# A change to a kernel

A Trainium2 kernel in Tile. Each change is traced through the code before it is run; then its result is given, and at the end why.

## The inputs

From the reference program:

~~~python
kernel_name = 'mk_sandwich_d2_jaxref_r8_bb7b89'
~~~

The reference program's inputs, by name, type and shape:

~~~text
L0_attn_hidden_states: float32 [4, 512, 256]
L0_attn_in_proj_w: float32 [4640, 256]
L0_attn_z_bias: float32 [256]
L0_attn_conv_w: float32 [4352, 4]
L0_attn_conv_b: float32 [4352]
L0_attn_D: float32 [32]
L0_attn_out_proj_w: float32 [256, 256]
L0_attn_norm1_w: float32 [256]
L0_attn_norm2_w: float32 [256]
L0_attn_gate_w: float32 [1024, 256]
L0_attn_up_w: float32 [1024, 256]
L0_attn_down_w: float32 [256, 1024]
L0_ffn_w_router: float32 [256, 8]
L0_ffn_w_fc: float32 [8, 256, 256]
L0_ffn_w_proj: float32 [8, 256, 256]
L1_attn_in_proj_w: float32 [512, 256]
L1_attn_gate_proj_w: float32 [512, 256]
L1_attn_out_proj_w: float32 [256, 512]
L1_attn_conv_weight: float32 [512, 4]
L1_attn_conv_bias: float32 [512]
L1_attn_dt_w: float32 [8, 64]
L1_attn_dt_b: float32 [8]
L1_attn_A_log: float32 [8, 64]
L1_attn_B: float32 [8, 64]
L1_attn_C: float32 [8, 64]
L1_attn_D: float32 [8, 64]
L1_ffn_gate: float32 [8, 256]
L1_ffn_expert_bias: float32 [8]
L1_ffn_w1: float32 [8, 128, 256]
L1_ffn_w2: float32 [8, 256, 128]
L1_ffn_w3: float32 [8, 128, 256]
L1_ffn_shared_w1: float32 [128, 256]
L1_ffn_shared_w2: float32 [256, 128]
L1_ffn_shared_w3: float32 [128, 256]
~~~

## The kernel

This version passes the check below. Parts that the changes do not touch are left out, as marked.

~~~python
from contextlib import ExitStack
import concourse.bass as bass
import concourse.tile as tile
from concourse import mybir
from concourse.masks import make_identity
from concourse._compat import with_exitstack
F32 = mybir.dt.float32
BF16 = mybir.dt.bfloat16
AF = mybir.ActivationFunctionType
ALU = mybir.AluOpType
AX = mybir.AxisListType
PSUM = bass.MemoryType.PSUM
B, L, DM = 4, 512, 256
P = 128
NC = L // P
NH = 32
NG = 8
EPS = 1e-5
COLS = [
    ("norm1", 2), ("norm2", 2), ("zb", 2), ("cw", 34 * 4), ("cb", 34), ("D0", 2),
    ("cw1", 16), ("cb1", 4), ("alog", 4), ("B1", 4), ("C1", 4), ("D1", 4),
]
# ... lines 23 to 26 left out
NCOL = _o
# ... lines 28 to 55 left out
):
    nc = tc.nc
    V, S, G, T = nc.vector, nc.scalar, nc.gpsimd, nc.tensor
    base = ctx.enter_context(tc.tile_pool(name="base", bufs=1))
    small = ctx.enter_context(tc.tile_pool(name="small", bufs=2))
    banks = [None]
    held = {"pj": 2, "df": 1, "cb": 1, "yA": 1, "yB": 1, "acc": 2, "a": 3, "b": 3}
    def ps(tag, n=1):
        bufs = held[tag]
        return banks[0].tile([P, n * 512], F32, tag=tag, name=f"ps_{tag}", bufs=bufs)
    xs = []
    for b in range(B):
        xt = base.tile([P, NC, DM], F32, tag=f"x{b}", name=f"x{b}")
        xs.append(xt)
    nc.sync.dma_start(out=xs[0], in_=x_in[0].rearrange("(c p) d -> p c d", p=P))
    col = base.tile([P, NCOL], F32, tag="col", name="col")
    nc.sync.dma_start(out=col, in_=cols)
    def cv(name, i=0):
        return col[:, OFF[name] + i : OFF[name] + i + 1]
    ident = base.tile([P, P], F32, tag="ident", name="ident")
    make_identity(nc, ident)
    nhalf = base.tile([P, NC], F32, tag="nhalf", name="nhalf")
    G.memset(nhalf, -0.5)
    rev = base.tile([P, 8], F32, tag="rev", name="rev")
    for i in range(8):
        G.memset(rev[:, i : i + 1], float(8 - i))
    def stats(src, s=""):
        st = small.tile([P, NC, 6], F32, tag="st" + s, name="st")
        mv = small.tile([P, NC, 2], F32, tag="mv" + s, name="mv")
        for c in range(NC):
            V.bn_stats(st[:, c, :], src[c] if isinstance(src, list) else src[:, c, :])
            V.bn_aggr(mv[:, c, :], st[:, c, :])
        return mv
    def rsqrt(src, tag):
        ve = small.tile([P, NC], F32, tag=tag + "e", name=tag + "e")
        V.tensor_scalar_add(ve, src, EPS)
        r = small.tile([P, NC], F32, tag=tag, name=tag)
        G.tensor_tensor(r, ve, nhalf, ALU.pow)
        return r
    def norm_to(dst, src, mv, r, c):
        V.tensor_scalar(dst, src, mv[:, c, 0:1], r[:, c : c + 1], ALU.subtract, ALU.mult)
    def transposed(dst, tiles, scale=None, bank="pj"):
        for k in range(2):
            p = ps(bank)
            for c in range(NC):
                T.transpose(p[:, c * P : (c + 1) * P], tiles[c][:, k * P : (k + 1) * P], ident)
            if scale is None:
                S.copy(dst[:, k, :], p)
            else:
                S.activation(dst[:, k, :], p, AF.Copy, scale=scale(k))
    def layernorm_T(xT, b, s):
        mv = stats(xs[b], s)
        r = rsqrt(mv[:, :, 1], "rs" + s)
        xn = h1s[b]
        for c in range(NC):
            norm_to(xn[:, c, :], xs[b][:, c, :], mv, r, c)
        transposed(xT, [xn[:, c, :] for c in range(NC)], None, s)
    taken = [None] * B
    def add_layernorm(b, parts, s, last=False):
        mv = stats(parts, s)
        r = rsqrt(mv[:, :, 1], "rs" + s)
        off = small.tile([P, NC], F32, tag=f"off{b}", name="off")
        V.tensor_tensor(off, mv[:, :, 0], r, ALU.mult)
        if taken[b] is not None:
            V.tensor_tensor(off, off, taken[b], ALU.add)
        taken[b] = off
        for c in range(NC):
            x = xs[b][:, c, :]
            V.scalar_tensor_tensor(x, parts[c], r[:, c : c + 1], x, ALU.mult, ALU.add)
            if last:
                V.tensor_scalar(x, x, off[:, c : c + 1], None, ALU.subtract)
    def quarters(banks2):
        return [banks2[c // 2][:, (c % 2) * DM : (c % 2 + 1) * DM] for c in range(NC)]
    def conv(dst, p, w, bias):
        S.activation(dst, p, AF.Identity, bias=bias, scale=w(3))
        for s in (1, 2, 3):
            V.scalar_tensor_tensor(dst[:, s:], p[:, : L - s], w(3 - s), dst[:, s:], ALU.mult, ALU.add)
    def log1p_exp(pool, z_ps, shape, tag, bias=None):
        e = pool.tile(shape, F32, tag=tag + "e", name=tag + "e", bufs=1)
# ... lines 135 to 138 left out
        S.activation(e, e, AF.Exp, scale=-1.0)
        u = pool.tile(shape, F32, tag=tag + "u", name=tag + "u", bufs=1)
# ... lines 141 to 145 left out
    def top1(l, pool, tag):
        shape = [P, NC, 8]
        m = pool.tile([P, NC], F32, tag=tag + "m", name=tag + "m")
        V.tensor_reduce(m, l, AX.X, ALU.max)
        r = pool.tile(shape, F32, tag=tag + "r", name=tag + "r")
        V.tensor_tensor(r, l, m.unsqueeze(2).to_broadcast(shape), ALU.is_equal)
        V.tensor_tensor(r, r, rev.unsqueeze(1).to_broadcast(shape), ALU.mult)
        q = pool.tile([P, NC], F32, tag=tag + "q", name=tag + "q")
        V.tensor_reduce(q, r, AX.X, ALU.max)
        V.tensor_tensor(r, r, q.unsqueeze(2).to_broadcast(shape), ALU.is_equal)
        return m, r
    def top2(l, pool):
        m1, o1 = top1(l, pool, "ta")
        l2 = pool.tile([P, NC, 8], F32, tag="tl", name="tl")
        V.scalar_tensor_tensor(l2, o1, -3e38, l, ALU.mult, ALU.add)
        m2, o2 = top1(l2, pool, "tb")
        return m1, o1, m2, o2
    def router(xT, w, bank):
        p = ps(bank)
        lg = p[:, : NC * 8].rearrange("p (c e) -> p c e", e=8)
        for c in range(NC):
            for k in range(2):
                T.matmul(lg[:, c, :], xT[:, k, c * P : (c + 1) * P], w[:, k, :], start=(k == 0), stop=(k == 1))
        return lg
    def weights_T(wt, bank):
        p = ps(bank)
        for c in range(NC):
            T.transpose(p[:8, c * P : (c + 1) * P], wt[:, c, :], ident)
        wT = wk.tile([8, L], F32, tag="wT" if bank == "a" else "sqe", name="wT", bufs=1)
        S.copy(wT, p[:8, :])
        return kept(wT, "wD" + bank)
    def kept(rows8, tag):
        d = dram.tile([8, L], F32, tag=tag, name=tag)
        nc.sync.dma_start(out=d, in_=rows8)
        return d
    def on_all(d, e, tag, bufs):
        t = wk.tile([P, L], F32, tag=tag, name=tag, bufs=bufs)
        nc.sync.dma_start(out=t, in_=d[e : e + 1, :].to_broadcast([P, L]))
        return t
    def rows(pt):
        return pt.rearrange("p (c d) -> p c d", d=DM)
    wst = ctx.enter_context(tc.tile_pool(name="wst", bufs=1))
    h1s = [base.tile([P, NC, DM], F32, tag=f"h{b}", name=f"h{b}") for b in range(B)]
    with ExitStack() as c1:
        w0 = c1.enter_context(tc.tile_pool(name="w0", bufs=1))
        wk = c1.enter_context(tc.tile_pool(name="wk0", bufs=1))
        banks[0] = c1.enter_context(tc.tile_pool(name="psum0", bufs=1, space=PSUM))
        win = w0.tile([P, 2, 4640], F32, tag="win", name="win")
        def load_win(a, z):
            nc.sync.dma_start(out=win[:, :, a:z], in_=w_in[:, :, a:z])
        load_win(0, 512)
        load_win(4608, 4640)
        for b in range(1, B):
            nc.scalar.dma_start(out=xs[b], in_=x_in[b].rearrange("(c p) d -> p c d", p=P))
        for g in range(NG):
            load_win(512 + g * 256, 768 + g * 256)
            load_win(2560 + g * 256, 2816 + g * 256)
        wo = w0.tile([P, 2, DM], F32, tag="wo", name="wo")
        nc.sync.dma_start(out=wo, in_=w_out)
        tri_u = w0.tile([P, P], F32, tag="tri_u", name="tri_u")
        G.memset(tri_u, 1.0)
        G.affine_select(out=tri_u, in_=tri_u, compare_op=ALU.is_ge, fill=0.0, base=0,
                        pattern=[[1, P]], channel_multiplier=-1)
        tri_s = w0.tile([P, P], F32, tag="tri_s", name="tri_s")
# ... lines 210 to 212 left out
        ones = w0.tile([P, P], F32, tag="ones", name="ones")
        G.memset(ones, 1.0)
        bdm = w0.tile([P, 4, 8], F32, tag="bdm", name="bdm")
# ... lines 216 to 219 left out
        pen = w0.tile([P, P], F32, tag="pen", name="pen")
        G.memset(pen, 1.0)
        part = w0.tile([P, 2], F32, tag="part", name="part")
# ... lines 223 to 234 left out
        named = w0.tile([P, 16], F32, tag="named", name="named")
# ... lines 236 to 241 left out
        for k in range(2):
            z = w0.tile([P, 8, P], BF16, tag=f"St{k}", name=f"St{k}")
# ... lines 244 to 246 left out
        alP = w0.tile([P, NC, P], F32, tag="alP", name="alP")
# ... lines 248 to 254 left out
        selE = w0.tile([P, 2, P], BF16, tag="selE", name="selE")
# ... lines 256 to 264 left out
        for k in range(2):
            z = w0.tile([P, NC, 4, 4, 32], F32, tag=f"xz{k}", name=f"xz{k}")
            G.memset(z, 0.0)
            xz.append(z)
        Hz = []
        for m in range(4):
            z = w0.tile([P, 3, 4, 32], F32, tag=f"Hz{m}", name=f"Hz{m}")
            G.memset(z, 0.0)
            Hz.append(z)
        eA = []
        for k in range(2):
            z = w0.tile([P, 4, 4, 8, 3], F32, tag=f"eA{k}", name=f"eA{k}")
            G.memset(z, 0.0)
            eA.append(z)
        def proj(uT, col0, n=P):
            p = ps("pj")
            for k in range(2):
                T.matmul(p[:n, :], win[:, k, col0 : col0 + n], uT[:, k, :], start=(k == 0), stop=(k == 1))
            return p
        class Batch:
            pass
        def second(t, k):
            for o in (0, 64):
                for i in range(3):
                    r0 = o + i * 16 + k * 8
                    for c in range(NC):
                        r = o + 48 + i * NC + c
                        nc.sync.dma_start(out=St[k][r : r + 1, :, :], in_=t.Mv[r0 : r0 + 8, c * P : (c + 1) * P])
            for c in (1, 2):
                G.tensor_copy(eA[k][:, :, :, :, c].rearrange("p m q d -> p q m d"),
                              t.ee[:, 2, c, k * 16 : (k + 1) * 16].rearrange("p (q m) -> p q m", m=4)
                              .unsqueeze(3).to_broadcast([P, 4, 4, 8]))
            p = proj(t.uT, 256 + k * P)
            xcT = wk.tile([P, L], F32, tag="xcT", name="xcT", bufs=3)
            conv(xcT, p, lambda i: cv("cw", k * 4 + i), cv("cb", k))
            t.xcT.append(xcT)
            yield
            p = ps("pj")
            for c in range(NC):
                T.transpose(p[:, c * P : (c + 1) * P], xcT[:, c * P : (c + 1) * P], ident)
            xd = wk.tile([P, 3, 16, 8], F32, tag="xd", name="xd", bufs=2)
            V.tensor_tensor(xd, p[:, : 3 * P].rearrange("p (c h e) -> p c h e", h=16, e=8),
                            t.ee[:, 1, 0:3, k * 16 : (k + 1) * 16].unsqueeze(3).to_broadcast([P, 3, 16, 8]), ALU.mult)
            t.xd.append(xd)
            for m in range(4):
                S.copy(xz[k][:, :, :, m, m * 8 : (m + 1) * 8].rearrange("p c q d -> p (c q) d"),
                       p.rearrange("p (a m d) -> p a m d", m=4, d=8)[:, :, m, :])
            yield
        def first(t):
# ... lines 314 to 316 left out
            q = small.tile([P, NC], F32, tag="q", name="q")
# ... lines 318 to 322 left out
            for c in range(NC):
                u = wk.tile([P, DM], F32, tag="u", name="u", bufs=4)
                norm_to(u, x[:, c, :], mv, r2, c)
                us.append(u)
            yield
            uT = wk.tile([P, 2, L], F32, tag="uT", name="uT", bufs=2)
            transposed(uT, us, lambda k: cv("norm1", k))
            t.uT = uT
            for c in range(NC):
                norm_to(h0[:, c, :], x[:, c, :], mv, r, c)
            yield
            p = ps("pj")
            for c in range(NC):
                for k in range(2):
                    T.matmul(p[:, c * NH : (c + 1) * NH], uT[:, k, c * P : (c + 1) * P], win[:, k, 4608:4640],
                             start=(k == 0), stop=(k == 1))
            dt = wk.tile([P, NC * NH], F32, tag="dt", name="dt", bufs=1)
            V.tensor_copy(dt, p[:, : NC * NH])
            yield
            l1p = log1p_exp(wk, dt, [P, NC * NH], "sp")
            al = wk.tile([P, NC, NH], F32, tag="al", name="al", bufs=1)
            alf = al.rearrange("p c h -> p (c h)")
# ... lines 345 to 351 left out
            yield
            t.zT = []
            for k in range(2):
                zT = wk.tile([P, L], F32, tag="zT", name="zT", bufs=3)
                S.activation(zT, proj(uT, k * P), AF.Silu, bias=cv("zb", k))
                t.zT.append(zT)
            yield
            p = ps("pj")
            for i, m in enumerate((tri_u, tri_s, ones)):
                T.matmul(p[:, i * P : (i + 1) * P], m, alf, start=True, stop=True)
            ee = wk.tile([P, 3, NC, NH], F32, tag="ee", name="ee", bufs=1)
            S.activation(ee.rearrange("p a c h -> p (a c h)"), p[:, : 3 * P], AF.Exp)
            t.ee = ee
            yield
            p = ps("pj")
            for c in range(NC):
                T.matmul(p[:, c * P : (c + 1) * P], alP[:, c, :], tri_u, start=True, stop=True)
            rest = wk.tile([P, L], F32, tag="rest", name="rest", bufs=1)
            hi = wk.tile([P, L], BF16, tag="hi", name="hi", bufs=2)
            V.tensor_copy(hi, p)
            V.scalar_tensor_tensor(rest, hi, part[:, 0:1], p, ALU.mult, ALU.add)
            hi = wk.tile([P, L], BF16, tag="hi", name="hi2", bufs=2)
            V.tensor_copy(hi, rest)
            Mv = wk.tile([P, L], BF16, tag="Mv", name="Mv", bufs=2)
# ... lines 376 to 379 left out
            for k in range(2):
                p = ps("pj")
                T.matmul(p, selE[:, k, :], Mv, start=True, stop=True)
                ebT = wk.tile([P, L], F32, tag="ebT", name="ebT", bufs=3)
                S.activation(ebT, p, AF.Exp)
                t.ebT.append(ebT)
                yield
            t.xcT, t.xd = [], []
            yield from second(t, 0)
        def load_pair(uT, pr):
            BT = wk.tile([P, L], F32, tag="BT", name="BT", bufs=4)
            m = 2 + pr
            conv(BT, proj(uT, 512 + pr * P), lambda t: cv("cw", m * 4 + t), cv("cb", m))
            CT = wk.tile([P, L], F32, tag="CT", name="CT", bufs=4)
            m2 = 18 + pr
            conv(CT, proj(uT, 2560 + pr * P), lambda t: cv("cw", m2 * 4 + t), cv("cb", m2))
            p = ps("pj")
            for c in range(3):
                T.transpose(p[:, c * P : (c + 1) * P], BT[:, c * P : (c + 1) * P], ident)
            bt = wk.tile([P, 3, P], F32, tag="bt", name="bt", bufs=3)
            S.copy(bt.rearrange("p c d -> p (c d)"), p[:, : 3 * P])
            return BT, CT, bt
        def scores(t, k, pair, BT, CT):
            df, cb = ps("df", 2), ps("cb", 2)
            for e in range(2):
                T.matmul(df[:, e * L : (e + 1) * L], St[k][e * 64 : e * 64 + 64, pair, :],
                         t.Mv[e * 64 : e * 64 + 64, :], start=True, stop=True)
            for c in range(NC):
                for e in range(2):
                    T.matmul(cb[:, e * L + c * P : e * L + (c + 1) * P],
                             BT[e * 64 : (e + 1) * 64, c * P : (c + 1) * P],
                             CT[e * 64 : (e + 1) * 64, c * P : (c + 1) * P], start=True, stop=True)
            sc = wk.tile([P, 2 * L], F32, tag="sc", name="sc", bufs=3)
            S.activation(sc, df, AF.Exp)
            V.tensor_tensor(sc, sc, cb, ALU.mult)
            scv = sc.rearrange("p (a i) -> p a i", i=P)
            G.affine_select(out=scv, in_=scv, compare_op=ALU.is_ge, fill=0.0, base=0,
                            pattern=[[0, 2 * NC], [1, P]], channel_multiplier=-1)
            return sc
        def states(t, k, m, pairs):
            p = ps("pj")
            for c in range(3):
                for i in range(2):
                    T.matmul(p[:, i * 48 : (i + 1) * 48].rearrange("p (e d c) -> p c e d", d=8, c=3)[:, c],
                             pairs[i][2][:, c, :],
                             t.xd[k][:, c].rearrange("p (i e m) d -> p i e m d", e=2, m=4)[:, i, :, m, :],
                             start=True, stop=True)
            H = wk.tile([P, 4, 8, 3], F32, tag="H", name="H", bufs=2)
            V.tensor_tensor_scan(H.rearrange("p q d c -> p (q d c)"),
                                 eA[k][:, m].rearrange("p q d c -> p (q d c)"), p[:, :96], 0.0, ALU.mult, ALU.add)
            V.tensor_tensor(Hz[m][:, :, :, m * 8 : (m + 1) * 8], H.rearrange("p q d c -> p c q d"),
                            bdm.unsqueeze(1).to_broadcast([P, 3, 4, 8]), ALU.mult)
        def batch(b):
            t = Batch()
            t.b = b
            return t
        t = batch(0)
        for _ in first(t):
            pass
        nxt = [load_pair(t.uT, 0), load_pair(t.uT, 1)]
        order = [(k, m) for k in range(2) for m in range(4)]
        for b in range(B):
            ahead = batch(b + 1) if b + 1 < B else None
            aside = second(t, 1)
            for g, (k, m) in enumerate(order):
                cur = nxt
                if m == 0:
                    yA, yB = ps("yA"), ps("yB")
                scs = [scores(t, k, i * 4 + m, cur[i][0], cur[i][1]) for i in range(2)]
                states(t, k, m, cur)
                next(aside, None)
                if g == 3:
                    for _ in aside:
                        pass
                if g + 1 < NG:
                    nxt = [load_pair(t.uT, 2 * g + 2), load_pair(t.uT, 2 * g + 3)]
                elif ahead:
                    for _ in aside:
                        pass
                    nxt = [load_pair(ahead.uT, 0), load_pair(ahead.uT, 1)]
                for c in range(NC):
                    for q in range(4):
                        T.matmul(yA[q * 32 : (q + 1) * 32, c * P : (c + 1) * P], xz[k][:, c, q, m, :],
                                 scs[q // 2][:, (q % 2) * L + c * P : (q % 2) * L + (c + 1) * P],
                                 start=(m == 0 and c == 0), stop=(m == 3 and c == 3), skip_group_check=True)
                for c in range(1, NC):
                    for q in range(4):
                        T.matmul(yB[q * 32 : (q + 1) * 32, c * P : (c + 1) * P], Hz[m][:, c - 1, q, :],
                                 cur[q // 2][1][:, c * P : (c + 1) * P],
                                 start=(m == 0 and c == 1), stop=(m == 3 and c == 3), skip_group_check=True)
                if m == 3:
                    gT, ebT = t.xcT[k], t.ebT[k]
                    V.scalar_tensor_tensor(gT, gT, cv("D0", k), yA, ALU.mult, ALU.add)
                    V.tensor_tensor(ebT[:, P:], ebT[:, P:], yB[:, P:], ALU.mult)
                    G.tensor_tensor(gT[:, P:], gT[:, P:], ebT[:, P:], ALU.add)
                    G.tensor_tensor(gT, gT, t.zT[k], ALU.mult)
                if g >= 3 and ahead:
                    if g == 3:
                        aside = first(ahead)
                    for _ in range(2):
                        next(aside, None)
            h0 = h1s[b]
            for c2 in range(2):
                p = ps("pj")
                for i in range(2):
                    c = c2 * 2 + i
                    for k in range(2):
                        T.matmul(p[:, i * DM : (i + 1) * DM], t.xcT[k][:, c * P : (c + 1) * P], wo[:, k, :],
                                 start=(k == 0), stop=(k == 1))
                V.tensor_tensor(h0[:, c2 * 2 : c2 * 2 + 2, :], h0[:, c2 * 2 : c2 * 2 + 2, :], rows(p), ALU.add)
            t = ahead
    w2 = ctx.enter_context(tc.tile_pool(name="w2", bufs=1))
    wk = ctx.enter_context(tc.tile_pool(name="wk2", bufs=1))
    dram = ctx.enter_context(tc.tile_pool(name="dram", bufs=2, space=bass.MemoryType.DRAM))
    banks[0] = ctx.enter_context(tc.tile_pool(name="psum", bufs=1, space=PSUM))
    def weight(src, tag, dt=F32):
        t = w2.tile(list(src.shape), dt, tag=tag, name=tag)
        (nc.sync if dt == F32 else nc.gpsimd).dma_start(out=t, in_=src)
        return t
    An = w2.tile([P, 4], F32, tag="An", name="An")
    S.activation(An, col[:, OFF["alog"] : OFF["alog"] + 4], AF.Exp)
    V.tensor_scalar_mul(An, An, -1.0)
    BC = w2.tile([P, 4], F32, tag="BC", name="BC")
    V.tensor_tensor(BC, col[:, OFF["B1"] : OFF["B1"] + 4], col[:, OFF["C1"] : OFF["C1"] + 4], ALU.mult)
    def before_ff(b, got):
        h1 = h1s[b]
        mv = stats(h1, "a")
        q = small.tile([P, NC], F32, tag="q", name="q")
        V.tensor_tensor(q, mv[:, :, 0], mv[:, :, 0], ALU.mult)
        V.tensor_tensor(q, q, mv[:, :, 1], ALU.add)
        r = rsqrt(q, "rsa")
        v = wk.tile([P, NC, DM], F32, tag="v", name="v", bufs=1)
        for c in range(NC):
            V.tensor_scalar_mul(v[:, c, :], h1[:, c, :], r[:, c : c + 1])
        yield 1.0
        vT = wk.tile([P, 2, L], F32, tag="xTa", name="vT", bufs=3)
        transposed(vT, [v[:, c, :] for c in range(NC)], lambda k: cv("norm2", k), "a")
        got.append(vT)
        yield 1.0
    def feed_forward(b, got):
        h1, vT = h1s[b], got[0]
        acc = [ps("acc"), ps("acc")]
        pend = []
        for f in range(9):
            if f < 8:
                we = wst.tile([P, 8, P], F32, tag="we", name="wf", bufs=3)
                nc.sync.dma_start(out=we[:, 0:2, :], in_=w_gate[:, :, f * P : (f + 1) * P])
                nc.sync.dma_start(out=we[:, 2:4, :], in_=w_up[:, :, f * P : (f + 1) * P])
                nc.sync.dma_start(out=we[:, 4:6, :].rearrange("p a c -> p (a c)"), in_=w_down[:, f, :])
                gp, up = ps("a"), ps("a")
                for i, p in enumerate((gp, up)):
                    for k in range(2):
                        T.matmul(p, we[:, i * 2 + k, :], vT[:, k, :], start=(k == 0), stop=(k == 1))
                sg = wk.tile([P, L], F32, tag="s2a", name="sg", bufs=2)
                S.activation(sg, gp, AF.Silu)
                hT = wk.tile([P, L], F32, tag="ha", name="hT", bufs=3)
                V.tensor_tensor(hT, sg, up, ALU.mult)
                pend.append((f, hT, we))
                yield 3.4
            if f > 0:
                i, h, wp = pend.pop(0)
                for c in range(NC):
                    T.matmul(acc[c // 2][:, (c % 2) * DM : (c % 2 + 1) * DM], h[:, c * P : (c + 1) * P],
                             wp[:, 4:6, :].rearrange("p a c -> p (a c)"), start=(i == 0 and c % 2 == 0),
                             stop=(i == 7 and c % 2 == 1), skip_group_check=True)
                yield 1.7
        for c2 in range(2):
            V.tensor_tensor(h1[:, c2 * 2 : c2 * 2 + 2, :], h1[:, c2 * 2 : c2 * 2 + 2, :], rows(acc[c2]), ALU.add)
        add_layernorm(b, [h1[:, c, :] for c in range(NC)], "a")
        yield 1.0
    def route0(b, got):
        xT = wk.tile([P, 2, L], F32, tag="xTa", name="xT0", bufs=3)
        layernorm_T(xT, b, "a")
        yield 1.0
        lg = small.tile([P, NC, 8], F32, tag="lg", name="lg")
        V.tensor_copy(lg, router(xT, wr, "a"))
        m1, o1, m2, o2 = top2(lg, small)
        V.tensor_tensor(m2, m2, m1, ALU.subtract)
        e = small.tile([P, NC], F32, tag="e", name="e")
        S.activation(e, m2, AF.Exp)
        p1 = small.tile([P, NC], F32, tag="p1", name="p1")
        V.tensor_scalar_add(p1, e, 1.0)
        V.reciprocal(p1, p1)
        V.tensor_tensor(e, e, p1, ALU.mult)
        shape = [P, NC, 8]
        V.tensor_tensor(o1, o1, p1.unsqueeze(2).to_broadcast(shape), ALU.mult)
        V.tensor_tensor(o2, o2, e.unsqueeze(2).to_broadcast(shape), ALU.mult)
        V.tensor_tensor(o1, o1, o2, ALU.add)
        yield 1.0
        got.append((xT, weights_T(o1, "a")))
        yield 1.0
    def experts0(b, got):
        xT, wT = got[0]
        acc = [ps("acc"), ps("acc")]
        pend = []
        def flush(n):
            while len(pend) > n:
                i, h, wp = pend.pop(0)
                for c in range(NC):
                    T.matmul(acc[c // 2][:, (c % 2) * DM : (c % 2 + 1) * DM], h[:, c * P : (c + 1) * P],
                             wp[:, 2 + i % 2, :], start=(i == 0 and c % 2 == 0), stop=(i == 15 and c % 2 == 1),
                             skip_group_check=True)
        for e in range(8):
            we = wst.tile([P, 4, DM], F32, tag="we", name="we", bufs=3)
# ... lines 584 to 586 left out
            for d in range(2):
# ... lines 588 to 590 left out
                rl = wk.tile([P, L], F32, tag="s2a", name="rl", bufs=2)
                S.activation(rl, p, AF.Relu)
                h = wk.tile([P, L], F32, tag="ha", name="h", bufs=3)
# ... lines 594 to 600 left out
        for c2 in range(2):
# ... lines 602 to 604 left out
    def mixer1(b):
        xT = wk.tile([P, 2, L], F32, tag="xTb", name="xT1", bufs=2)
        layernorm_T(xT, b, "b")
        yield 1.0
        X = wk.tile([P, 4, L], F32, tag="q8", name="X", bufs=2)
        for m in range(4):
            p = ps("b")
            for k in range(2):
                T.matmul(p, w1i[:, k, m * P : (m + 1) * P], xT[:, k, :], start=(k == 0), stop=(k == 1))
            cx = wk.tile([P, L], F32, tag="s2b", name="cx", bufs=2)
            conv(cx, p, lambda t, m=m: cv("cw1", m * 4 + t), cv("cb1", m))
            S.activation(X[:, m, :], cx, AF.Silu)
            yield 1.7
        Gt = wk.tile([P, 4, L], F32, tag="q8", name="Gt", bufs=2)
        for m in range(4):
            p = ps("b")
            for k in range(2):
                T.matmul(p, w1g[:, k, m * P : (m + 1) * P], xT[:, k, :], start=(k == 0), stop=(k == 1))
            S.activation(Gt[:, m, :], p, AF.Sigmoid)
            yield 1.7
        dp = ps("b")
        for m in range(4):
            T.matmul(dp[:8, :], dtw[:, m, :], X[:, m, :], start=(m == 0), stop=(m == 3))
        yield 3.4
        dts = log1p_exp(wk, dp[:8, :], [8, L], "sq", bias=dtb)
        rel = wk.tile([8, L], F32, tag="sqe", name="rel", bufs=1)
        V.tensor_scalar(rel, dp[:8, :], dtb, 0.0, ALU.add, ALU.max)
        V.tensor_tensor(dts, dts, rel, ALU.add)
        dD = kept(dts, "dD")
        for m in range(4):
            a = wk.tile([P, L], F32, tag="db", name="db", bufs=2)
            for i in range(2):
                nc.sync.dma_start(out=a[i * 64 : (i + 1) * 64, :],
                                  in_=dD[2 * m + i : 2 * m + i + 1, :].to_broadcast([64, L]))
            u = wk.tile([P, L], F32, tag="hb", name="uu", bufs=4)
            V.scalar_tensor_tensor(u, a, BC[:, m : m + 1], X[:, m, :], ALU.mult, ALU.mult)
            S.activation(a, a, AF.Exp, scale=An[:, m : m + 1])
            s = wk.tile([P, L], F32, tag="hb", name="ss", bufs=4)
            V.tensor_tensor_scan(s, a, u, 0.0, ALU.mult, ALU.add)
            V.scalar_tensor_tensor(s, X[:, m, :], cv("D1", m), s, ALU.mult, ALU.add)
            V.tensor_tensor(Gt[:, m, :], s, Gt[:, m, :], ALU.mult)
            yield 0.9
        outs = []
        for c2 in range(2):
            p = ps("b")
            for i in range(2):
                c = c2 * 2 + i
                for m in range(4):
                    T.matmul(p[:, i * DM : (i + 1) * DM], Gt[:, m, c * P : (c + 1) * P], w1o[:, m, :],
                             start=(m == 0), stop=(m == 3))
            outs.append(p)
            yield 3.4
        add_layernorm(b, quarters(outs), "b")
        yield 1.0
    def experts1(b):
        xT = wk.tile([P, 2, L], F32, tag="xTb", name="xT2", bufs=2)
        layernorm_T(xT, b, "b")
        yield 1.0
        sc = small.tile([P, NC, 8], F32, tag="lg1", name="sg")
        S.activation(sc, router(xT, fg, "b"), AF.Sigmoid)
        sel = small.tile([P, NC, 8], F32, tag="sel", name="sel")
        V.tensor_tensor(sel, sc, fb.unsqueeze(1).to_broadcast([P, NC, 8]), ALU.add)
        _, o1, _, o2 = top2(sel, small)
        V.tensor_tensor(o1, o1, o2, ALU.add)
        V.tensor_tensor(o1, o1, sc, ALU.mult)
        yield 1.0
        def gated(dst, w1, w3, rhs):
            gp, up = ps("b"), ps("b")
            for p, w in ((gp, w1), (up, w3)):
                for k in range(2):
                    T.matmul(p, w[:, k, :], rhs[:, k, :], start=(k == 0), stop=(k == 1))
            sg = wk.tile([P, L], F32, tag="s2b", name="sg", bufs=2)
            S.activation(sg, gp, AF.Silu)
            V.tensor_tensor(dst, sg, up, ALU.mult)
        hs = wk.tile([P, L], F32, tag="hs", name="hs", bufs=1)
        gated(hs, sw1, sw3, xT)
        yield 3.4
        wT = weights_T(o1, "b")
        he = wk.tile([P, 8, L], BF16, tag="he", name="he", bufs=1)
        for e in range(8):
            wb = on_all(wT, e, "wbb", 3)
            xb = wk.tile([P, 2, L], BF16, tag="xb", name="xb", bufs=2)
            V.tensor_tensor(xb, xT, wb.unsqueeze(1).to_broadcast([P, 2, L]), ALU.mult)
            gated(he[:, e, :], fw1[:, e, :, :], fw3[:, e, :, :], xb)
            yield 1.8
        outs = []
        for c2 in range(2):
            p = ps("b")
            for i in range(2):
                c = c2 * 2 + i
                o = p[:, i * DM : (i + 1) * DM]
                T.matmul(o, hs[:, c * P : (c + 1) * P], sw2, start=True, stop=False)
                for e in range(8):
                    T.matmul(o, he[:, e, c * P : (c + 1) * P], fw2[:, e, :], start=False, stop=(e == 7))
            outs.append(p)
            yield 2.6
        add_layernorm(b, quarters(outs), "b", last=True)
        nc.sync.dma_start(out=out[b].rearrange("(c p) d -> p c d", p=P), in_=xs[b])
        yield 0.0
    def together(*lanes):
        live = [[0.0, n, total, iter(gens)] for n, (total, gens) in enumerate(lanes)]
        def one_by_one(gens):
            for g in gens:
                yield from g()
        for l in live:
            l[3] = one_by_one(l[3])
        while live:
            live.sort(key=lambda l: (l[0], l[1]))
            l = live[0]
            step = next(l[3], None)
            if step is None:
                live.pop(0)
            else:
                l[0] += step / l[2]
    got, gotf = [[] for _ in range(B)], [[] for _ in range(B)]
    FF, R0, E0, M1, E1 = 46.0, 3.0, 62.0, 25.0, 28.0
    def fb0(b):
        return lambda: before_ff(b, gotf[b])
    def ff(b):
        return lambda: feed_forward(b, gotf[b])
    def r0(b):
        return lambda: route0(b, got[b])
    def e0(b):
        return lambda: experts0(b, got[b])
    def m1(b):
        return lambda: mixer1(b)
    def e1(b):
        return lambda: experts1(b)
    together((1.0, [fb0(0)]))
    together((FF, [ff(0)]), (FF / 2, [fb0(1)]))
# ... lines 735 to 748 left out
    together((FF, [ff(1)]), (FF / 2, [r0(0)]))
    together((E0 + FF, [e0(0), ff(2)]), (E0 / 4, [fb0(2), r0(1)]))
    together((E0 + FF, [e0(1), ff(3)]), (E0 / 4, [fb0(3), r0(2)]), (M1 + E1, [m1(0), e1(0)]))
    together((E0, [e0(2)]), (E0 / 4, [r0(3)]), (M1, [m1(1)]))
    together((E0, [e0(3)]), (M1, [m1(2)]))
    together((M1, [m1(3)]), (2 * E1, [e1(1), e1(2)]))
    together((E1, [e1(3)]))
def _arranged(i):
    import numpy as np
    def f(n):
        return np.asarray(i[n])
    def kt(w, k):
        return np.ascontiguousarray(w.reshape(k, P, -1).transpose(1, 0, 2))
    def cols(v):
        return v.reshape(-1, P).T
    a, z = "L0_attn_", "L1_attn_"
    o = np.arange(2048).reshape(2, 2, 2, 4, 64).transpose(0, 3, 1, 2, 4).reshape(-1)
    o = np.concatenate([np.arange(256), 256 + o, 2304 + o])
    w_in = f(a + "in_proj_w")
    w_in = np.concatenate([w_in[:256], w_in[256:4608][o], w_in[4608:]])
# ... lines 769 to 817 left out
def kernel(**inputs):
# ... lines 819 to 825 left out
    for name, a in _arranged(inputs).items():
        a = _np.ascontiguousarray(a)
        arrays[f"in_{name}_dram"] = a
        args.append(nc.dram_tensor(f"in_{name}_dram", a.shape, _mybir.dt.from_np(a.dtype), kind="ExternalInput").ap())
    o = nc.dram_tensor("out_0_dram", (B, L, DM), _mybir.dt.float32, kind="ExternalOutput").ap()
# ... lines 831 to 835 left out
~~~

## The check

Each version is built for the chip and then run in the instruction-level simulator with its race detector on. The run must end, and the outputs must be finite and agree with the reference within bounds. A version can fail by a data race, a semaphore race, a deadlock, NaN or inf, wrong values, a read of memory that it has not written, or a refusal by the build. The simulator fills memory that was never written with NaN and refuses most reads of bytes that still belong to an earlier tile. Tile gives a tile its slot at its first write; tiles of one tag take their slots in the order in which the code first writes them, while other ready work may be reordered; a deadlock over slots is found when the kernel is built. The race detector takes semaphore waits and drains, with what follows from them, as order. Queue order serves between TensorE's matmuls and transposes, except in the row-tile case below; on another engine it does not order a compute instruction's write after an earlier compute instruction's read, whatever the distance. It also counts as data races, when nothing orders them, two engines on one PSUM bank and 32-partition quadrant, reads included; two matmuls from different row tiles of one tiling mode into one bank and quadrant; and two Pool instructions in which different Q7 cores both read or both write the same 16 partitions, the cores being counted from each operand's start partition. A wait on an engine's compute instruction covers its earlier compute instructions. Most reads of SBUF or PSUM bytes last written under another tensor's name are refused, padding included.

## Change 1, to the kernel above

~~~diff
--- before.py
+++ after.py
@@ -59,7 +59,7 @@
     base = ctx.enter_context(tc.tile_pool(name="base", bufs=1))
     small = ctx.enter_context(tc.tile_pool(name="small", bufs=2))
     banks = [None]
-    held = {"pj": 2, "df": 1, "cb": 1, "yA": 1, "yB": 1, "acc": 2, "a": 3, "b": 3}
+    held = {"pj": 2, "dc": 1, "yA": 1, "yB": 1, "acc": 2, "a": 2, "b": 4}
     def ps(tag, n=1):
         bufs = held[tag]
         return banks[0].tile([P, n * 512], F32, tag=tag, name=f"ps_{tag}", bufs=bufs)
@@ -186,20 +186,79 @@
         return pt.rearrange("p (c d) -> p c d", d=DM)
     wst = ctx.enter_context(tc.tile_pool(name="wst", bufs=1))
     h1s = [base.tile([P, NC, DM], F32, tag=f"h{b}", name=f"h{b}") for b in range(B)]
+    def before_ff(b, got):
+        h1 = h1s[b]
+        mv = stats(h1, "a")
+        q = small.tile([P, NC], F32, tag="q", name="q")
+        V.tensor_tensor(q, mv[:, :, 0], mv[:, :, 0], ALU.mult)
+        V.tensor_tensor(q, q, mv[:, :, 1], ALU.add)
+        r = rsqrt(q, "rsa")
+        v = wk.tile([P, NC, DM], F32, tag="v", name="v", bufs=1)
+        for c in range(NC):
+            V.tensor_scalar_mul(v[:, c, :], h1[:, c, :], r[:, c : c + 1])
+        yield 1.0
+        vT = wk.tile([P, 2, L], F32, tag="vT", name="vT", bufs=1)
+        transposed(vT, [v[:, c, :] for c in range(NC)], lambda k: cv("norm2", k), "a")
+        got.append(vT)
+        yield 1.0
+    def feed_forward(b, got):
+        h1, vT = h1s[b], got[0]
+        for half in range(2):
+            hs, wds = [], []
+            for f in range(half * 4, half * 4 + 4):
+                we = wst.tile([P, 4, P], F32, tag="wf", name="wf", bufs=2)
+                nc.sync.dma_start(out=we[:, 0:2, :], in_=w_gate[:, :, f * P : (f + 1) * P])
+                nc.sync.dma_start(out=we[:, 2:4, :], in_=w_up[:, :, f * P : (f + 1) * P])
+                wd = wst.tile([P, DM], F32, tag="wd", name="wd", bufs=5)
+                nc.sync.dma_start(out=wd, in_=w_down[:, f, :])
+                gp, up = ps("a"), ps("a")
+                for k in range(2):
+                    T.matmul(gp, we[:, k, :], vT[:, k, :], start=(k == 0), stop=(k == 1))
+                th = wk.tile([P, L], F32, tag="th", name="th", bufs=2)
+                S.activation(th, gp, AF.Tanh, scale=0.5)
+                V.scalar_tensor_tensor(th, th, 1.0, gp, ALU.add, ALU.mult)
+                yield 1.7
+                for k in range(2):
+                    T.matmul(up, we[:, 2 + k, :], vT[:, k, :], start=(k == 0), stop=(k == 1))
+                hT = wk.tile([P, L], F32, tag="hT", name="hT", bufs=5)
+                V.scalar_tensor_tensor(hT, th, 0.5, up, ALU.mult, ALU.mult)
+                hs.append(hT)
+                wds.append(wd)
+                yield 1.7
+            for c2 in range(2):
+                acc = ps("a")
+                for i in range(2):
+                    c = c2 * 2 + i
+                    for f in range(4):
+                        T.matmul(acc[:, i * DM : (i + 1) * DM], hs[f][:, c * P : (c + 1) * P], wds[f],
+                                 start=(f == 0), stop=(f == 3))
+                    if i == 0:
+                        yield 1.7
+                h = h1[:, c2 * 2 : c2 * 2 + 2, :]
+                V.tensor_tensor(h, h, rows(acc), ALU.add)
+                yield 1.7
+        add_layernorm(b, [h1[:, c, :] for c in range(NC)], "a")
+        yield 1.0
+    def ff_lane(b):
+        got = []
+        yield from before_ff(b, got)
+        yield from feed_forward(b, got)
     with ExitStack() as c1:
         w0 = c1.enter_context(tc.tile_pool(name="w0", bufs=1))
         wk = c1.enter_context(tc.tile_pool(name="wk0", bufs=1))
         banks[0] = c1.enter_context(tc.tile_pool(name="psum0", bufs=1, space=PSUM))
-        win = w0.tile([P, 2, 4640], F32, tag="win", name="win")
-        def load_win(a, z):
-            nc.sync.dma_start(out=win[:, :, a:z], in_=w_in[:, :, a:z])
-        load_win(0, 512)
-        load_win(4608, 4640)
+        win = w0.tile([P, 2, 544], F32, tag="win", name="win")
+        nc.sync.dma_start(out=win[:, :, :512], in_=w_in[:, :, :512])
+        nc.sync.dma_start(out=win[:, :, 512:], in_=w_in[:, :, 4608:])
         for b in range(1, B):
             nc.scalar.dma_start(out=xs[b], in_=x_in[b].rearrange("(c p) d -> p c d", p=P))
-        for g in range(NG):
-            load_win(512 + g * 256, 768 + g * 256)
-            load_win(2560 + g * 256, 2816 + g * 256)
+        def load_group(g):
+            t = w0.tile([P, 2, 2, 2 * P], F32, tag="wg", name="wg", bufs=3)
+            for i in range(2):
+                o = 512 + i * 2048 + g * 256
+                nc.sync.dma_start(out=t[:, i], in_=w_in[:, :, o : o + 256])
+            return t
+        wgs = [load_group(0), load_group(1)]
         wo = w0.tile([P, 2, DM], F32, tag="wo", name="wo")
         nc.sync.dma_start(out=wo, in_=w_out)
         tri_u = w0.tile([P, P], F32, tag="tri_u", name="tri_u")
@@ -276,10 +335,10 @@
             z = w0.tile([P, 4, 4, 8, 3], F32, tag=f"eA{k}", name=f"eA{k}")
             G.memset(z, 0.0)
             eA.append(z)
-        def proj(uT, col0, n=P):
+        def proj(uT, w):
             p = ps("pj")
             for k in range(2):
-                T.matmul(p[:n, :], win[:, k, col0 : col0 + n], uT[:, k, :], start=(k == 0), stop=(k == 1))
+                T.matmul(p, w[:, k, :], uT[:, k, :], start=(k == 0), stop=(k == 1))
             return p
         class Batch:
             pass
@@ -294,7 +353,7 @@
                 G.tensor_copy(eA[k][:, :, :, :, c].rearrange("p m q d -> p q m d"),
                               t.ee[:, 2, c, k * 16 : (k + 1) * 16].rearrange("p (q m) -> p q m", m=4)
                               .unsqueeze(3).to_broadcast([P, 4, 4, 8]))
-            p = proj(t.uT, 256 + k * P)
+            p = proj(t.uT, win[:, :, 256 + k * P : 256 + (k + 1) * P])
             xcT = wk.tile([P, L], F32, tag="xcT", name="xcT", bufs=3)
             conv(xcT, p, lambda i: cv("cw", k * 4 + i), cv("cb", k))
             t.xcT.append(xcT)
@@ -334,7 +393,7 @@
             p = ps("pj")
             for c in range(NC):
                 for k in range(2):
-                    T.matmul(p[:, c * NH : (c + 1) * NH], uT[:, k, c * P : (c + 1) * P], win[:, k, 4608:4640],
+                    T.matmul(p[:, c * NH : (c + 1) * NH], uT[:, k, c * P : (c + 1) * P], win[:, k, 512:544],
                              start=(k == 0), stop=(k == 1))
             dt = wk.tile([P, NC * NH], F32, tag="dt", name="dt", bufs=1)
             V.tensor_copy(dt, p[:, : NC * NH])
@@ -353,7 +412,7 @@
             t.zT = []
             for k in range(2):
                 zT = wk.tile([P, L], F32, tag="zT", name="zT", bufs=3)
-                S.activation(zT, proj(uT, k * P), AF.Silu, bias=cv("zb", k))
+                S.activation(zT, proj(uT, win[:, :, k * P : (k + 1) * P]), AF.Silu, bias=cv("zb", k))
                 t.zT.append(zT)
             yield
             p = ps("pj")
@@ -386,42 +445,48 @@
                 yield
             t.xcT, t.xd = [], []
             yield from second(t, 0)
-        def load_pair(uT, pr):
-            BT = wk.tile([P, L], F32, tag="BT", name="BT", bufs=4)
-            m = 2 + pr
-            conv(BT, proj(uT, 512 + pr * P), lambda t: cv("cw", m * 4 + t), cv("cb", m))
-            CT = wk.tile([P, L], F32, tag="CT", name="CT", bufs=4)
-            m2 = 18 + pr
-            conv(CT, proj(uT, 2560 + pr * P), lambda t: cv("cw", m2 * 4 + t), cv("cb", m2))
+        class Pair:
+            pass
+        def load_pair(uT, wg, pr, pair):
+            for i, tag in enumerate(("BT", "CT")):
+                t = wk.tile([P, L], F32, tag=tag, name=tag, bufs=4)
+                m = 2 + i * 16 + pr
+                j = pr % 2
+                conv(t, proj(uT, wg[:, i, :, j * P : (j + 1) * P]), lambda t, m=m: cv("cw", m * 4 + t), cv("cb", m))
+                setattr(pair, tag, t)
+                yield
             p = ps("pj")
             for c in range(3):
-                T.transpose(p[:, c * P : (c + 1) * P], BT[:, c * P : (c + 1) * P], ident)
-            bt = wk.tile([P, 3, P], F32, tag="bt", name="bt", bufs=3)
-            S.copy(bt.rearrange("p c d -> p (c d)"), p[:, : 3 * P])
-            return BT, CT, bt
-        def scores(t, k, pair, BT, CT):
-            df, cb = ps("df", 2), ps("cb", 2)
+                T.transpose(p[:, c * P : (c + 1) * P], pair.BT[:, c * P : (c + 1) * P], ident)
+            pair.bt = wk.tile([P, 3, P], F32, tag="bt", name="bt", bufs=3)
+            S.copy(pair.bt.rearrange("p c d -> p (c d)"), p[:, : 3 * P])
+            yield
+        def scores(t, k, pair, of, scs):
+            df = ps("dc", 2)
             for e in range(2):
                 T.matmul(df[:, e * L : (e + 1) * L], St[k][e * 64 : e * 64 + 64, pair, :],
                          t.Mv[e * 64 : e * 64 + 64, :], start=True, stop=True)
+            sc = wk.tile([P, 2 * L], F32, tag="sc", name="sc", bufs=3)
+            S.activation(sc, df, AF.Exp)
+            yield
+            cb = ps("dc", 2)
             for c in range(NC):
                 for e in range(2):
                     T.matmul(cb[:, e * L + c * P : e * L + (c + 1) * P],
-                             BT[e * 64 : (e + 1) * 64, c * P : (c + 1) * P],
-                             CT[e * 64 : (e + 1) * 64, c * P : (c + 1) * P], start=True, stop=True)
-            sc = wk.tile([P, 2 * L], F32, tag="sc", name="sc", bufs=3)
-            S.activation(sc, df, AF.Exp)
+                             of.BT[e * 64 : (e + 1) * 64, c * P : (c + 1) * P],
+                             of.CT[e * 64 : (e + 1) * 64, c * P : (c + 1) * P], start=True, stop=True)
             V.tensor_tensor(sc, sc, cb, ALU.mult)
             scv = sc.rearrange("p (a i) -> p a i", i=P)
             G.affine_select(out=scv, in_=scv, compare_op=ALU.is_ge, fill=0.0, base=0,
                             pattern=[[0, 2 * NC], [1, P]], channel_multiplier=-1)
-            return sc
+            scs.append(sc)
+            yield
         def states(t, k, m, pairs):
             p = ps("pj")
             for c in range(3):
                 for i in range(2):
                     T.matmul(p[:, i * 48 : (i + 1) * 48].rearrange("p (e d c) -> p c e d", d=8, c=3)[:, c],
-                             pairs[i][2][:, c, :],
+                             pairs[i].bt[:, c, :],
                              t.xd[k][:, c].rearrange("p (i e m) d -> p i e m d", e=2, m=4)[:, i, :, m, :],
                              start=True, stop=True)
             H = wk.tile([P, 4, 8, 3], F32, tag="H", name="H", bufs=2)
@@ -436,27 +501,45 @@
         t = batch(0)
         for _ in first(t):
             pass
-        nxt = [load_pair(t.uT, 0), load_pair(t.uT, 1)]
         order = [(k, m) for k in range(2) for m in range(4)]
+        nxt = [Pair(), Pair()]
+        for i in range(2):
+            for _ in load_pair(t.uT, wgs[0], i, nxt[i]):
+                pass
+        wgs.pop(0)
         for b in range(B):
             ahead = batch(b + 1) if b + 1 < B else None
             aside = second(t, 1)
+            side = ff_lane(b - 1) if b > 0 else iter(())
             for g, (k, m) in enumerate(order):
                 cur = nxt
                 if m == 0:
                     yA, yB = ps("yA"), ps("yB")
-                scs = [scores(t, k, i * 4 + m, cur[i][0], cur[i][1]) for i in range(2)]
+                if g == NG - 1:
+                    for _ in aside:
+                        pass
+                of = t if g + 1 < NG else ahead
+                nxt = [Pair(), Pair()]
+                loads = [iter(()), iter(())]
+                if of:
+                    wg = wgs.pop(0)
+                    if ahead or g + 2 < NG:
+                        wgs.append(load_group((g + 2) % NG))
+                    loads = [load_pair(of.uT, wg, (2 * g + 2) % (2 * NG) + i, nxt[i]) for i in range(2)]
+                scs = []
+                parts = [scores(t, k, i * 4 + m, cur[i], scs) for i in range(2)]
+                for i in range(2):
+                    for gen in (parts[i], loads[i], parts[i], loads[i], side):
+                        next(gen, None)
+                    if i == 0:
+                        next(loads[0], None)
                 states(t, k, m, cur)
                 next(aside, None)
+                next(loads[1], None)
                 if g == 3:
                     for _ in aside:
                         pass
-                if g + 1 < NG:
-                    nxt = [load_pair(t.uT, 2 * g + 2), load_pair(t.uT, 2 * g + 3)]
-                elif ahead:
-                    for _ in aside:
-                        pass
-                    nxt = [load_pair(ahead.uT, 0), load_pair(ahead.uT, 1)]
+                next(side, None)
                 for c in range(NC):
                     for q in range(4):
                         T.matmul(yA[q * 32 : (q + 1) * 32, c * P : (c + 1) * P], xz[k][:, c, q, m, :],
@@ -465,7 +548,7 @@
                 for c in range(1, NC):
                     for q in range(4):
                         T.matmul(yB[q * 32 : (q + 1) * 32, c * P : (c + 1) * P], Hz[m][:, c - 1, q, :],
-                                 cur[q // 2][1][:, c * P : (c + 1) * P],
+                                 cur[q // 2].CT[:, c * P : (c + 1) * P],
                                  start=(m == 0 and c == 1), stop=(m == 3 and c == 3), skip_group_check=True)
                 if m == 3:
                     gT, ebT = t.xcT[k], t.ebT[k]
@@ -473,11 +556,14 @@
                     V.tensor_tensor(ebT[:, P:], ebT[:, P:], yB[:, P:], ALU.mult)
                     G.tensor_tensor(gT[:, P:], gT[:, P:], ebT[:, P:], ALU.add)
                     G.tensor_tensor(gT, gT, t.zT[k], ALU.mult)
+                next(side, None)
                 if g >= 3 and ahead:
                     if g == 3:
                         aside = first(ahead)
                     for _ in range(2):
                         next(aside, None)
+            for _ in side:
+                pass
             h0 = h1s[b]
             for c2 in range(2):
                 p = ps("pj")
@@ -501,54 +587,8 @@
     V.tensor_scalar_mul(An, An, -1.0)
     BC = w2.tile([P, 4], F32, tag="BC", name="BC")
     V.tensor_tensor(BC, col[:, OFF["B1"] : OFF["B1"] + 4], col[:, OFF["C1"] : OFF["C1"] + 4], ALU.mult)
-    def before_ff(b, got):
-        h1 = h1s[b]
-        mv = stats(h1, "a")
-        q = small.tile([P, NC], F32, tag="q", name="q")
-        V.tensor_tensor(q, mv[:, :, 0], mv[:, :, 0], ALU.mult)
-        V.tensor_tensor(q, q, mv[:, :, 1], ALU.add)
-        r = rsqrt(q, "rsa")
-        v = wk.tile([P, NC, DM], F32, tag="v", name="v", bufs=1)
-        for c in range(NC):
-            V.tensor_scalar_mul(v[:, c, :], h1[:, c, :], r[:, c : c + 1])
-        yield 1.0
-        vT = wk.tile([P, 2, L], F32, tag="xTa", name="vT", bufs=3)
-        transposed(vT, [v[:, c, :] for c in range(NC)], lambda k: cv("norm2", k), "a")
-        got.append(vT)
-        yield 1.0
-    def feed_forward(b, got):
-        h1, vT = h1s[b], got[0]
-        acc = [ps("acc"), ps("acc")]
-        pend = []
-        for f in range(9):
-            if f < 8:
-                we = wst.tile([P, 8, P], F32, tag="we", name="wf", bufs=3)
-                nc.sync.dma_start(out=we[:, 0:2, :], in_=w_gate[:, :, f * P : (f + 1) * P])
-                nc.sync.dma_start(out=we[:, 2:4, :], in_=w_up[:, :, f * P : (f + 1) * P])
-                nc.sync.dma_start(out=we[:, 4:6, :].rearrange("p a c -> p (a c)"), in_=w_down[:, f, :])
-                gp, up = ps("a"), ps("a")
-                for i, p in enumerate((gp, up)):
-                    for k in range(2):
-                        T.matmul(p, we[:, i * 2 + k, :], vT[:, k, :], start=(k == 0), stop=(k == 1))
-                sg = wk.tile([P, L], F32, tag="s2a", name="sg", bufs=2)
-                S.activation(sg, gp, AF.Silu)
-                hT = wk.tile([P, L], F32, tag="ha", name="hT", bufs=3)
-                V.tensor_tensor(hT, sg, up, ALU.mult)
-                pend.append((f, hT, we))
-                yield 3.4
-            if f > 0:
-                i, h, wp = pend.pop(0)
-                for c in range(NC):
-                    T.matmul(acc[c // 2][:, (c % 2) * DM : (c % 2 + 1) * DM], h[:, c * P : (c + 1) * P],
-                             wp[:, 4:6, :].rearrange("p a c -> p (a c)"), start=(i == 0 and c % 2 == 0),
-                             stop=(i == 7 and c % 2 == 1), skip_group_check=True)
-                yield 1.7
-        for c2 in range(2):
-            V.tensor_tensor(h1[:, c2 * 2 : c2 * 2 + 2, :], h1[:, c2 * 2 : c2 * 2 + 2, :], rows(acc[c2]), ALU.add)
-        add_layernorm(b, [h1[:, c, :] for c in range(NC)], "a")
-        yield 1.0
     def route0(b, got):
-        xT = wk.tile([P, 2, L], F32, tag="xTa", name="xT0", bufs=3)
+        xT = wk.tile([P, 2, L], F32, tag="xTa", name="xT0", bufs=2)
         layernorm_T(xT, b, "a")
         yield 1.0
         lg = small.tile([P, NC, 8], F32, tag="lg", name="lg")
@@ -676,11 +716,11 @@
             sg = wk.tile([P, L], F32, tag="s2b", name="sg", bufs=2)
             S.activation(sg, gp, AF.Silu)
             V.tensor_tensor(dst, sg, up, ALU.mult)
-        hs = wk.tile([P, L], F32, tag="hs", name="hs", bufs=1)
+        hs = wk.tile([P, L], F32, tag="hs", name="hs", bufs=2)
         gated(hs, sw1, sw3, xT)
         yield 3.4
         wT = weights_T(o1, "b")
-        he = wk.tile([P, 8, L], BF16, tag="he", name="he", bufs=1)
+        he = wk.tile([P, 8, L], BF16, tag="he", name="he", bufs=2)
         for e in range(8):
             wb = on_all(wT, e, "wbb", 3)
             xb = wk.tile([P, 2, L], BF16, tag="xb", name="xb", bufs=2)
@@ -716,12 +756,10 @@
                 live.pop(0)
             else:
                 l[0] += step / l[2]
-    got, gotf = [[] for _ in range(B)], [[] for _ in range(B)]
+    got = [[] for _ in range(B)]
     FF, R0, E0, M1, E1 = 46.0, 3.0, 62.0, 25.0, 28.0
-    def fb0(b):
-        return lambda: before_ff(b, gotf[b])
     def ff(b):
-        return lambda: feed_forward(b, gotf[b])
+        return lambda: ff_lane(b)
     def r0(b):
         return lambda: route0(b, got[b])
     def e0(b):
@@ -730,8 +768,6 @@
         return lambda: mixer1(b)
     def e1(b):
         return lambda: experts1(b)
-    together((1.0, [fb0(0)]))
-    together((FF, [ff(0)]), (FF / 2, [fb0(1)]))
     wr = weight(w_router, "wr")
     w1i = weight(w1_in, "w1i")
     w1g = weight(w1_gate, "w1g")
@@ -746,13 +782,13 @@
     sw1 = weight(s_w1, "sw1")
     sw3 = weight(s_w3, "sw3")
     sw2 = weight(s_w2, "sw2")
-    together((FF, [ff(1)]), (FF / 2, [r0(0)]))
-    together((E0 + FF, [e0(0), ff(2)]), (E0 / 4, [fb0(2), r0(1)]))
-    together((E0 + FF, [e0(1), ff(3)]), (E0 / 4, [fb0(3), r0(2)]), (M1 + E1, [m1(0), e1(0)]))
+    together((FF, [ff(3)]), (R0, [r0(0)]))
+    together((E0, [e0(0)]), (E0 / 4, [r0(1)]))
+    together((E0, [e0(1)]), (E0 / 4, [r0(2)]), (M1, [m1(0)]))
     together((E0, [e0(2)]), (E0 / 4, [r0(3)]), (M1, [m1(1)]))
     together((E0, [e0(3)]), (M1, [m1(2)]))
-    together((M1, [m1(3)]), (2 * E1, [e1(1), e1(2)]))
-    together((E1, [e1(3)]))
+    together((M1, [m1(3)]), (2 * E1, [e1(0), e1(1)]))
+    together((E1, [e1(2)]), (E1, [e1(3)]))
 def _arranged(i):
     import numpy as np
     def f(n):
~~~

### Trace

**Step 1. The hunks.**
- `held`: df and cb become `dc`; "a" goes from 3 to 2; "b" goes from 3 to 4.
- `before_ff` and `feed_forward` move ahead of the first phase. They get new tags vT, wf, wd, th, hT, and Tanh replaces Silu. `ff_lane` is new.
- `win` shrinks to 544 columns; `load_group` streams tag wg with 3 slots.
- `proj` takes a weight view, and its callers follow (xcT, dt, zT).
- `load_pair` and `scores` become generators; `Pair` is new; `states` reads `.bt`.
- The batch loop interleaves `parts`, `loads`, `side`; yB reads `.CT`.
- xTa goes from 3 to 2, hs and he from 1 to 2; the `together` lists change.

**Step 2. PSUM.** A `[P, 512]` F32 tile is one bank. The first phase uses pj 2, dc 2 (one tile of two banks), yA 1, yB 1, a 2, which is 8. The second uses acc 2, a 2, b 4, again 8. Both fill the eight banks exactly.

**Step 3. Weight addresses.** `o = 512 + i * 2048 + g * 256` gives 512 and 2560 for g=0, the old bases. For pr=3, j=1 and g=1, BT starts at 512+256+128=896, the old 512+3·128. `wg[:, i, :, j * P : (j + 1) * P]` is [P,2,128], and `w[:, k, :]` is [128,128]. The dt columns 4608:4640 now sit at 512:544, filled by the second win DMA.

**Step 4. Does `wgs` hold the right group?** It starts as [0,1]; pairs 0 and 1 use group 0, and the pop leaves [1]. At g=0 group 1 is popped and 2 appended; pairs 2 and 3 match. At g=6 group 7 is popped and `(6+2)%8=0` appended. At g=7 group 0 is popped with pairs 0 and 1 of `ahead`, and group 1 is appended. In the last batch, g=5 appends 7, g=6 pops it and appends nothing, and at g=7 `of` is None. No pop meets an empty list. Three slots suffice: group g+2 takes the slot of g-1, whose projections were coded at g-2.

**Step 5. Are all pair parts made before use?** `load_pair` has three yields. `loads[0]` gets two nexts in the tuple and one at `if i == 0`; `loads[1]` gets two and one after `states`. So BT, CT and bt all exist next trip. Each `scores` gets two nexts, and `scs.append(sc)` precedes its second yield, so scs has two entries in order 0, 1.

**Step 6. Slots in the loop.** bt has 3: two of cur and nxt's first; nxt's second is written after `states`, which frees cur's first. BT and CT have 4: two cur plus two nxt. sc has 3: the fourth needs the previous trip's first, read by yA matmuls coded earlier. dc has 1: cb waits for `S.activation(sc, df, AF.Exp)`, coded earlier, and the next df waits for the multiply by cb. No write needs a release coded later.

**Step 7. Row tiles in dc.** e=0 reads partitions 0–63 and writes bank 0; e=1 reads 64–127 and writes bank 1, for df and cb alike. Two row tiles never share a bank within dc, and the exp read lies between df and cb.

**Step 8. Draining `aside` earlier at g=7.** `first(ahead)` ends in `second(ahead, 0)`, which writes St[0], eA[0] and xz[0], while g=7 uses k=1. xcT needs t's two and ahead's first, so three. xd's new tile takes the k=0 slot, last read at g=3. `ahead.uT` is complete before `loads` reads it.

**Step 9. The feed-forward lane.** Batch b runs `ff_lane(b - 1)`, after `h0` received its projection at the end of b-1. It yields 2+24+1=27 times; eight trips offer four nexts each, 32, and `for _ in side` drains it inside c1. `wk` and `banks[0]` are looked up when executed, so wk0 and psum0 serve. th becomes (tanh(g/2)+1)·g, then times 0.5 and up: SiLU times up. Each such VectorE instruction has one PSUM input; the Trainium skill's PSUM page allows at most one.

**Step 10. Its accumulators.** In acc, columns 0:256 finish f=0..3 before columns 256:512 start. The second start clears bits over the bank, not data, as the Trainium skill's PSUM page states, and the first group is already complete. hT and wd have 5 slots: f=5 needs a tile of half 0, whose last readers are coded before it.

**Step 11. Could "a" with two slots block phase two?** acc stays open over one yield. gp and up are consumed within their own steps. acc's remaining matmuls need no new slot, so they can run and release it.

**Step 12. The second schedule.** ff(0..2) finish in phase one. Each e0 follows its r0, each m1 its e0, each e1 its m1. xTa has r0(b+1) beside e0(b), two. Two e1 lanes take two each of xTb, hs, he, wDb and tar. b holds at most two outs per lane, four. sqe is consumed within its step.

**Step 13. SBUF space.** Phase one, printed tiles: base 34208; w0 about 53216 (win 4352, wg 12288, xz 16384); wk0 about 100096, of which v, vT, th, hT are 22528; wst 21504 with we; small about 3520. That is 212544 against about 212,800 (about 208 KiB). If every wst and small tag counts from the start, about 300 bytes remain. Further tiles in lines left out of `first`, `log1p_exp` and the constant setup could pass the limit, so the total cannot be formed. Phase two, with he and hs doubled, comes to about 206000 before what `experts0` hides. This remains open.

**Step 14. Weighing.** No printed line gives a wrong index, an unwritten read or a cyclic wait. The riskiest new access is cb overwriting df's banks, closed by the exp on df coded before `cb = ps("dc", 2)`, which the slot release waits for. The remaining danger is a refusal for SBUF space. The forecast is a pass, with H the chief alternative.

Verdict before the run: it passes the check (chance of passing: 68 in 100).

### Result

The version passed the check. It also gave the right result on a Trainium2 chip.

## Why change 1 passed

A near version deadlocked:

~~~text
DeadlockException: Deadlock detected!
Tile hs_8504 (needed by I-8513, InstTensorTensor from kernel.py::718) is waiting for a slot of tag 'hs' (without tag= or offset=, a tile's tag is its name) of pool 'wk2' (bufs=1); all of that tag's slots are held by hs_8494.
Tile he_8546 (needed by I-8559, InstTensorTensor from kernel.py::718) is waiting for a slot of tag 'he' (without tag= or offset=, a tile's tag is its name) of pool 'wk2' (bufs=1); all of that tag's slots are held by he_8523.
Tile sg_8570 (needed by I-8571, InstActivation from kernel.py::717) is waiting for a slot of tag 's2b' of pool 'wk2' (bufs=2); all of that tag's slots are held by sg_8511, sg_8557.
[cut]
~~~

From that version to this one:

~~~diff
--- before.py
+++ after.py
@@ -717,9 +717,9 @@
             S.activation(sg, gp, AF.Silu)
             V.tensor_tensor(dst, sg, up, ALU.mult)
-        hs = wk.tile([P, L], F32, tag="hs", name="hs", bufs=1)
+        hs = wk.tile([P, L], F32, tag="hs", name="hs", bufs=2)
         gated(hs, sw1, sw3, xT)
         yield 3.4
         wT = weights_T(o1, "b")
-        he = wk.tile([P, 8, L], BF16, tag="he", name="he", bufs=1)
+        he = wk.tile([P, 8, L], BF16, tag="he", name="he", bufs=2)
         for e in range(8):
             wb = on_all(wT, e, "wbb", 3)
~~~

The delicate place is `together((E1, [e1(2)]), (E1, [e1(3)]))`. Two `experts1` lanes with equal totals alternate step by step. Each writes `hs` and `he` early, and the matmuls of the `outs` loop read them only at the lane's end. So both lanes' tiles are live at once, and `bufs=2` on both tags gives each lane its own.

With `bufs=1`, the near version's `hs_8504` waits for `hs_8494` and `he_8546` for `he_8523`. The waiting instructions I-8513 and I-8559 come from `V.tensor_tensor(dst, sg, up, ALU.mult)`, which also reads the SiLU tile, so `sg_8511` and `sg_8557` are likely their inputs and cannot be freed. These fill both `s2b` slots, and `sg_8570` waits. It is likely the first lane's next expert; without it that lane never reaches its `outs` matmuls, which would release `hs_8494` and `he_8523`. The message is cut there.

The deciding rule: a tile waits for a slot of its tag at its first write, and a slot is free only after its holder's last reader. The kernel before this change kept one slot each safely, since every `together` list ran `experts1` in one lane only, as in `(2 * E1, [e1(1), e1(2)])`.

The trace in hindsight. Step 1 has one slip: it lists `dt` among the callers of `proj`, but the `dt` matmuls read `win[:, k, 512:544]` directly, as they read `win` before; nothing rests on it. Step 12 decided it: "Two e1 lanes take two each of xTb, hs, he, wDb and tar" gives, for `hs` and `he`, exactly the count that the near version lacked. It did not follow how one slot would jam `s2b`, and step 14 named the `dc` banks as the riskiest access instead of these tags.

Recounted: 27 yields against 32 offers, eight PSUM banks per phase, and in step 13 base 34208, w0 53216, wk0 100096 and wst 21504 all agree. The `small` figure, the phase-two sum and any hidden tiles rested on left-out lines or estimates; the pass settles that space sufficed.

To carry over. When a schedule change runs two copies of a generator side by side, check every tag whose tile is written early and read only at the generator's end: it needs a slot per live copy, or waiting writers can hold the shared scratch tiles that the first copy needs to finish.
